# A change to a kernel

A Trainium2 kernel in raw Bass for eight cores. Each change is traced through the code before it is run; then its result is given, and at the end why.

## The inputs

The reference program's inputs, by name, type and shape, before any split over the cores:

~~~text
x: float32 [8, 256, 256]
ctx_2048: float32 [8, 1601, 256]
mask_BxS2_ff1: float32 [8, 1601]
L0_xattn_ln_w: float32 [256]
L0_xattn_ln_b: float32 [256]
L0_xattn_wq: float32 [2048, 256]
L0_xattn_wq_scale: float32 []
L0_xattn_q_in_scale: float32 [256]
L0_xattn_wqx: float32 [2048, 256]
L0_xattn_wqx_scale: float32 []
L0_xattn_qx_in_scale: float32 [256]
L0_xattn_wk: float32 [1024, 256]
L0_xattn_wk_scale: float32 []
L0_xattn_k_in_scale: float32 [256]
L0_xattn_wv: float32 [1024, 256]
L0_xattn_wv_scale: float32 []
L0_xattn_v_in_scale: float32 [256]
L0_xattn_w_kv_x: float32 [2048, 256]
L0_xattn_qln_w: float32 [128]
L0_xattn_qln_b: float32 [128]
L0_xattn_kln_w: float32 [128]
L0_xattn_kln_b: float32 [128]
L0_xattn_qxln_w: float32 [128]
L0_xattn_qxln_b: float32 [128]
L0_xattn_kxln_w: float32 [128]
L0_xattn_kxln_b: float32 [128]
L0_xattn_wproj: float32 [256, 4096]
L0_xattn_proj_w_scale: float32 []
L0_xattn_proj_in_scale: float32 []
L0_xattn_proj_smooth: float32 [4096]
L0_ffn_factors: float32 [8, 256, 256]
L0_ffn_bias: float32 [256]
L1_xattn_Wq: float32 [256, 256]
L1_xattn_bq: float32 [256]
L1_xattn_Wk: float32 [256, 256]
L1_xattn_bk: float32 [256]
L1_xattn_Wv: float32 [256, 256]
L1_xattn_bv: float32 [256]
L1_xattn_Wqf: float32 [64, 16]
L1_xattn_Wkf: float32 [64, 16]
L1_xattn_Wo: float32 [256, 256]
L1_xattn_bo: float32 [256]
L1_ffn_W_syn: float32 [1024, 256]
L1_ffn_b_syn: float32 [1024]
L1_ffn_W_out: float32 [256, 1024]
L1_ffn_b_out: float32 [256]
L1_ffn_gamma: float32 [256]
L1_ffn_beta: float32 [256]
~~~

## The kernel

This version passes the check below. Parts that the changes do not touch are left out, as marked.

~~~python
from contextlib import ExitStack
import concourse.bass as bass
from concourse import mybir
F32 = mybir.dt.float32
BF16 = mybir.dt.bfloat16
F16 = mybir.dt.float16
U16 = mybir.dt.uint16
U32 = mybir.dt.uint32
I32 = mybir.dt.int32
ALU = mybir.AluOpType
ACT = mybir.ActivationFunctionType
AX = mybir.AxisListType
CORES, P = 8, 128
S, H, T = 256, 256, 1601
NG, HPG, D = 8, 2, 128
ST, KC = S // P, H // P
# ... lines 17 to 20 left out
UNITS = 1 + HPG * ST
STEPS = NG * UNITS
TP = TT * P
WCOLS = (2 * HPG + 4) * D
WMAIN, WPROJ = KC * WCOLS, 2 * HPG * H
# ... lines 26 to 32 left out
LH, LD, LF = 16, 16, 64
VW = LD + 1
N = 1024
TOPK = int(N * (1.0 - 0.9))
TOPK_ROUNDS = -(-TOPK // 8)
VALUE_BITS = 31
SCALAR_BITS = 23
WARM, BUSY, LAST_ROUNDS = 6, [3, 3, 1, 1, 3], range(5, VALUE_BITS - SCALAR_BITS)
# ... lines 41 to 56 left out
def flat(ap):
    return ap.rearrange("p a b -> p (a b)")
def tile_rows(t):
    return P if t < TT - 1 else TAIL
class Seen:
    def __init__(self):
        self.n = {}
    def next(self, sem, by=1):
        self.n[id(sem)] = self.n.get(id(sem), 0) + by
        return self.n[id(sem)]
    def uses(self, sem):
        return self.next(sem) - 1
def build(nc, x, ctx_t, mask, wg, wp, cols, rows, ident_in, gamma, beta, factors, w_small, wf, wsyn, wout, bv_rows, out):
    es = ExitStack()
    with es:
# ... lines 72 to 75 left out
        def sem(name):
            return es.enter_context(nc.semaphore(name))
        ident, ones = sb("ident", [P, P]), sb("ones", [P, P])
# ... lines 79 to 87 left out
        b_syn_rows = sb("b_syn_rows", [P, N])
# ... lines 89 to 101 left out
        bd_sb = sb("bd_sb", [P, 2, 8 * LF])
# ... lines 103 to 115 left out
        proj_scale = sb("proj_scale", [P, NG])
        xres = sb("xres", [P, 3, ST, H])
        xn = sb("xn", [P, ST, H])
        xT_space = sb("xT_space", [P, KC * S])
        xT = xT_space[:].rearrange("p (k s) -> p k s", k=KC)
        bnst, mv = sb("bnst", [P, ST, 6]), sb("mv", [P, ST, 2])
        vare, rstd = sb("vare", [P, ST]), sb("rstd", [P, ST])
# ... lines 123 to 127 left out
        w16p = [sb(f"w16p{j}", [P, 2, WPROJ], F16) for j in range(2)]
# ... lines 129 to 146 left out
        fbf, fm = sb("fbf", [P, 2, S], BF16), sb("fm", [P, 2, S], BF16)
        fsum = xT_space[:, 0:S]
        kvT = xT_space[:, S:2 * S]
        catT = sb("catT", [P, 2, 2 * HPG, S], F16)
# ... lines 151 to 162 left out
        syn_sb = w16m[0][:].rearrange("p a n -> p (a n)").bitcast(F32).rearrange("p (k n) -> p k n", k=KC)
        wout_sb = w16m[1][:].rearrange("p a n -> p (a n)").bitcast(F32).rearrange("p (c h) -> p c h", h=H)
        small_sb = wraw[0][:, 0:2 * KC * H].rearrange("p (m k h) -> p m k h", m=2, k=KC)
        fac_sb = wraw[1][:, 0:KC * H].rearrange("p (k h) -> p k h", k=KC)
        wdump = b_syn_rows[:].bitcast(BF16)
        gammav = wraw[0][:, 2 * KC * H:2 * KC * H + H]
        betav = wraw[0][:, 2 * KC * H + H:2 * KC * H + 2 * H]
        ffn_bias_rows, bo_rows = [wraw[0][:, 2 * KC * H + n * H:2 * KC * H + (n + 1) * H] for n in (2, 3)]
        b_out_rows = bvv
        facs = nat[:, 0:8 * KC * H].rearrange("p (r n) -> p r n", r=8)
        tern = [[kx16[:, 0].rearrange("p a n -> p (a n)").bitcast(F32)[:, 0:N],
                 v32[:, 0].rearrange("p t d -> p (t d)")[:, 0:N]], [nat[:, n * N:n * N + N] for n in range(2)]]
        magnitudes = kx16[:, 0].rearrange("p a n -> p (a n)")[:, 0:2 * N].bitcast(BF16)
        lqT = stage[:, :, 0:S]
        big = early
        lqf = big[:, 0:8 * S].rearrange("p (a s) -> p a s", a=8)
        hidT = big[:, 8 * S:16 * S].rearrange("p (a s) -> p a s", a=8)
        z = big[:, 16 * S:16 * S + ST * N].rearrange("p (s n) -> p s n", s=ST)
        zw = xp[:, :, 0:N]
        den = sb("den", [P, ST * LH])
        m8 = sb("m8", [P, 8])
        bound = sb("bound", [P, 1])
        bound_bits = bound[:].bitcast(U16)
        lead, lead_next = sb("lead", [P, 1]), sb("lead_next", [P, 1])
        keys = zw[:, 0, :].bitcast(I32)
        count, step = sb("count", [P, 2]), sb("step", [P, 2])
        compared = [early[:, 24 * S:24 * S + N // 2].bitcast(BF16), pT_self[:].rearrange("p h t s -> p (h t s)")[:, 0:N // 2].bitcast(BF16)]
        yout = xn
        pS = ps("pS", [P, 4, 512])
        pT = [ps(f"pT{i}", [P, 512]) for i in range(2)]
        pO = ps("pO", [P, 512])
        pM = ps("pM", [P, 512])
        pS_all = pS[:, :, :].rearrange("p a b -> p (a b)")
        early_in, small_in, late_in = sem("early_in"), sem("small_in"), sem("late_in")
        ctx_in = [sem(f"ctx_in{k}") for k in range(KC)]
        bd_in, mask_in, syn_in, fac_in, out_sent = sem("bd_in"), sem("mask_in"), sem("syn_in"), sem("fac_in"), sem("out_sent")
        raw_in = [sem(f"raw{j}_in") for j in range(2)]
        NEARLY, NLATE = 3, 7
        pool_ok = sem("pool_ok")
        s_full, sc_full, s_free = sem("s_full"), sem("sc_full"), sem("s_free")
        t_full, t_free = [sem(f"t{i}_full") for i in range(2)], [sem(f"t{i}_free") for i in range(2)]
        kv_full, lv_full, o_full, r_full, o_free = sem("kv_full"), sem("lv_full"), sem("o_full"), sem("r_full"), sem("o_free")
        f_full, f_free = sem("f_full"), sem("f_free")
        m_full, p_full, m_free, x_free = sem("m_full"), sem("p_full"), sem("m_free"), sem("x_free")
        xvar_ready, xrstd_ready, xn_ready = sem("xvar_ready"), sem("xrstd_ready"), sem("xn_ready")
        xT_ready, xs_ready, xq_ready = sem("xT_ready"), sem("xs_ready"), sem("xq_ready")
        lsquares_ready, lsquares_full, ltop_ready, lroot_ready = [sem(n) for n in ("lsquares_ready", "lsquares_full", "ltop_ready", "lroot_ready")]
        ctx_top_ready, ctx_top_full, tops_ready, tops_full = [sem(n) for n in ("ctx_top_ready", "ctx_top_full", "tops_ready", "tops_full")]
        ctx_scaled, ctx_hi, ctx_ready = sem("ctx_scaled"), sem("ctx_hi"), sem("ctx_ready")
        small_ready, lscale_ready, ln16_ready = sem("small_ready"), sem("lscale_ready"), sem("ln16_ready")
        lk_ready, lkf_ready, lkf_used, lv_ready = sem("lk_ready"), sem("lkf_ready"), sem("lkf_used"), sem("lv_ready")
        w_scaled, w_hi, w_made, w_used = sem("w_scaled"), sem("w_hi"), sem("w_made"), sem("w_used")
        squares_ready, squares_full, wtop_ready = sem("squares_ready"), sem("squares_full"), sem("wtop_ready")
        nat_in, var_ready, norm_ready = sem("nat_in"), sem("var_ready"), sem("norm_ready")
        staged, lo_made = sem("staged"), sem("lo_made")
        max_ready, exp_done, p_ready = sem("max_ready"), sem("exp_done"), sem("p_ready")
        fq_in, fq_ready, cat_ready = sem("fq_in"), sem("fq_ready"), sem("cat_ready")
        diag_ready = sem("diag_ready")
        abs_ready, abs_scaled, fac_ready = sem("abs_ready"), sem("abs_scaled"), sem("fac_ready")
# ... lines 222 to 227 stand in the diff
        def operand(j, n):
            if n < 13:
                lo, w = [(0, 512), (512, 512), (1024, 256)][n - 10]
                return [qk16[:, j, a, lo:lo + w] for a in range(2)], w
            lo, w = 512 * (n - 13), 512 if n < 16 else P
            return [kx16[:, j, a, lo:lo + w] for a in range(2)], w
        def chunks(u):
            return [(0, 4), (4, 8)] if u == 0 else [(lo, min(lo + 4, TT)) for lo in range(0, TT, 4)]
        def turned(u, c):
            if u == 0:
                return pT[c % 2][:], flat(pT_self[:, c])
# ... lines 239 to 284 left out
        def _(sp_):
            def load_package(p):
                if p >= 2:
                    sp_.wait_ge(w_made, p - 1)
# ... lines 289 to 292 left out
            for dst, src in [(xres[:, 0, :, :], x.rearrange("(s p) h -> p s h", p=P)), (colv[:], cols), (ident[:], ident_in)]:
                sp_.dma_start(dst, src).then_inc(early_in, 16)
# ... lines 295 to 297 left out
            for dst, src in [(bvv[:], bv_rows), (mask_sb[:], mask)]:
                sp_.dma_start(dst, src).then_inc(mask_in, 16)
            for p in range(1, PACKAGES):
                load_package(p)
            sp_.wait_ge(w_used, NG)
            sp_.dma_start(syn_sb, wsyn).then_inc(syn_in, 16)
            sp_.dma_start(wout_sb, wout).then_inc(syn_in, 16)
            for n, m in enumerate((0, 3)):
                sp_.dma_start(small_sb[:, n, :, :], w_small[:, m, :, :]).then_inc(late_in, 16)
            sp_.dma_start(gammav, gamma).then_inc(late_in, 16)
            sp_.dma_start(betav, beta).then_inc(late_in, 16)
            sp_.dma_start(wraw[0][:, 2 * KC * H + 2 * H:2 * KC * H + 4 * H], rows[:, 0:2 * H]).then_inc(late_in, 16)
            sp_.dma_start(b_out_rows[:], rows[:, 2 * H:3 * H]).then_inc(late_in, 16)
            sp_.dma_start(b_syn_rows[:], rows[:, 3 * H:3 * H + N]).then_inc(late_in, 16)
            sp_.wait_ge(lo_made, 7 * NG)
# ... lines 313 to 318 left out
        def _(pool):
            seen = Seen()
            def x_rsqrt(s0=0, s1=ST):
                pool.wait_ge(xvar_ready, seen.next(xvar_ready))
                pool.tensor_tensor(vare[:, s0:s1], mv[:, s0:s1, 1], eps_col[:, s0:s1], ALU.add)
                pool.drain()
                pool.tensor_tensor(rstd[:, s0:s1], vare[:, s0:s1], half_col[:, s0:s1], ALU.pow).then_inc(xrstd_ready, 1)
            def normalise(batch):
                rows_, stats, n = [(nat[:, 0:ST * 5 * D].rearrange("p (r d) -> p r d", d=D), mv_q, ST * 5),
                                   (kn[:, 0:BATCH_A], mv_k[:, 0:BATCH_A], BATCH_A),
                                   (kn[:, BATCH_A:TT], mv_k[:, BATCH_A:TT], TT - BATCH_A)][batch]
                pool.wait_ge(var_ready, seen.next(var_ready))
# ... lines 331 to 335 left out
                pool.tensor_tensor(rows_, rows_, rstd_n[:, 0:n].unsqueeze(2).to_broadcast([P, n, D]), ALU.mult).then_inc(norm_ready, 1)
            def low_part(j, n):
                pool.wait_ge(staged, seen.next(staged))
                k = seen.n[id(staged)] - 1
                o, w = operand(j, n)
                pool.tensor_tensor(o[1], stage[:, k % 2, 0:w], o[0], ALU.subtract).then_inc(lo_made, 1)
            def round_outputs():
                k = seen.next(fq_ready) - 1
                g, h = divmod(k, 4)
                pool.wait_ge(fq_ready, k + 1)
                pool.tensor_tensor(fsum, fbf[:, k % 2, :], fm[:, k % 2, :], ALU.add)
                pool.drain()
                pool.tensor_tensor(catT[:, g % 2, h, :], fsum, fm[:, k % 2, :], ALU.subtract).then_inc(cat_ready, 1)
                pool.drain()
            def bound_by_bits():
                pool.memset(lead[:], 0.5 - 2.0 ** -(SCALAR_BITS + 1))
                pool.drain().then_inc(bound_ready, 1)
                for n in range(SCALAR_BITS):
# ... lines 354 to 356 left out
                    pool.tensor_scalar(lead[:], count[:, 0:1], N - 2 * TOPK + 1.0, lead_next[:], ALU.is_le, ALU.add).then_inc(bound_ready, 1)
# ... lines 358 to 377 left out
            normalise(1)
            low_part(0, 11)
            normalise(2)
            low_part(0, 13)
            for U in range(STEPS + 2):
# ... lines 383 to 389 stand in the diff
                    normalise(0)
                for slot in range(4):
                    for n, g in items_at(U, slot):
                        if n >= 10:
                            low_part(g % 2, n)
                if r == 4:
                    for _ in outputs_done:
                        round_outputs()
                if r == 2 and more:
                    normalise(1)
                if r == 3 and more:
                    normalise(2)
            for _ in range(2):
                for s in range(ST):
                    x_rsqrt(s, s + 1)
# ... lines 405 to 415 stand in the diff
        def _(act):
            seen = Seen()
            def copy(o, i, scale=1.0):
                return act.activation(o, i, ACT.Copy, scale=scale)
            def item(n, G, slot=0):
                j = G % 2
                bank, free = item_bank(slot, n)
                act.wait_ge(m_full, seen.next(m_full))
                if n < 2:
                    copy(flat(qn[:, n, 0:2, :]), bank[:, 0:256], gsp[:, j, 0:1])
                    i = copy(flat(qn[:, n, 2:4, :]), bank[:, 256:512], gsp[:, j, 1:2])
                    i.then_inc(free, 1)
                elif n == 2:
                    kv_ = bank.rearrange("p (s c) -> p s c", s=ST)
                    copy(qn[:, :, 4, :], kv_[:, :, 0:D], gsp[:, j, 2:3])
                    copy(v32[:, G % VALUES, TT:TT + ST, :], kv_[:, :, D:2 * D]).then_inc(free, 1)
                elif n < 10:
# ... lines 433 to 436 left out
                    copy(v32[0:m, G % VALUES, t:t + k, :], kv_[:, :, D:2 * D]).then_inc(free, 1)
                else:
# ... lines 439 to 443 left out
                    act.activation(stage[:, k % 2, 0:w], bank[:, 0:w], ACT.Identity, bias=ln16[:, 4 + c:5 + c],
                                   scale=ln16[:, c:c + 1]).then_inc(free, 1)
# ... lines 446 to 450 left out
            def weight_squares(p, cols):
# ... lines 452 to 455 left out
                for c in cols:
                    if c < 2 and p < NG:
                        part = [main[:, :, 0:6 * D], main[:, :, 6 * D:8 * D]][c]
# ... lines 459 to 466 left out
            def exps(U):
# ... lines 468 to 476 left out
                i.then_inc(s_free, 1)
                act.drain().then_inc(exp_done, 1)
            def take_turned(U, which):
                u = U % UNITS
                for c in range(len(chunks(u))):
                    if c // 2 == which:
                        full = seen.next(t_full[c % 2])
                        if not turned_by_vector(c):
                            src, dst = turned(u, c)
                            act.wait_ge(t_full[c % 2], full)
                            copy(dst, src).then_inc(t_free[c % 2], 1)
            def outputs(U, late):
                for g, h in finished_at(U, late):
                    k = seen.next(o_full) - 1
                    act.wait_ge(o_full, k + 1)
                    if k >= 2:
                        act.wait_ge(fq_ready, k - 1)
                    if h < 2:
                        copy(fq[:, k % 2, :], pO[:, 0:S], cat_scale[:, g, h:h + 1]).then_inc(o_free, 1)
# ... lines 496 to 498 left out
            def ternary(w, which, stages):
                inverse = absum[:, 2 + which:3 + which]
                work = [(ACT.Identity, dict(scale=inverse, bias=round_cols[:, 0:1])), (ACT.Identity, dict(bias=round_cols[:, 1:2])),
                        (ACT.Sign, {})]
                for n in stages:
                    func, kw = work[n]
                    for half in range(2):
                        dst = tern[which][half]
                        act.activation(dst, dst if n else w[:, half * N:half * N + N], func, **kw)
                    act.drain()
                if stages[-1] == len(work) - 1:
                    act.sem_inc(tern_made, 1)
            def x_transposed():
                for s in range(ST):
                    act.wait_ge(t_full[s], seen.next(t_full[s]))
                    copy(xT[:, :, s * P:s * P + P], pT[s][:, 0:KC * P].rearrange("p (k s) -> p k s", k=KC)).then_inc(t_free[s], 1)
# ... lines 515 to 517 left out
            for h in range(8):
                act.dma_start(bd_sb[LD * h:LD * h + LD, :, LF * h:LF * h + LF], wf).then_inc(bd_in, 16)
# ... lines 520 to 525 left out
            act.wait_ge(t_full[0], seen.next(t_full[0]))
# ... lines 527 to 536 left out
            for c in range(4):
                act.wait_ge(s_full, seen.next(s_full))
# ... lines 539 to 542 left out
                i.then_inc(s_free, 1)
# ... lines 544 to 548 left out
            for t in range(TT + 2):
                if t < TT:
# ... lines 551 to 554 left out
                    act.activation(lkfb[t % 2][0:m, :].rearrange("p (o r n) -> p r o n", o=KC, r=4),
                                   pS[0:m, :, 0:S].rearrange("p r (o n) -> p r o n", o=KC), ACT.Relu).then_inc(f_free, 1)
# ... lines 557 to 572 left out
            for U in range(STEPS + 1):
                G, r = divmod(U, UNITS)
                turns = 0 < U <= STEPS
# ... lines 576 to 580 left out
                if U < STEPS and r not in EXPS_LATE:
                    exps(U)
                for n, g in items_at(U, 1):
                    item(n, g, 1)
                if U < STEPS and r in EXPS_LATE:
                    exps(U)
# ... lines 587 to 593 stand in the diff
                if 0 < U < STEPS:
                    take_turned(U - 1, 1)
                for n, g in items_at(U, 3):
                    item(n, g, 3)
                if r in (1, 2) and G + 3 < PACKAGES:
                    weight_squares(G + 3, [[0], [1, 2]][r - 1])
                if G == NG - 1 and r == 1:
                    act.wait_ge(syn_in, 16 * 2)
                    for n, w in enumerate((syn_sb, wout_sb)):
# ... lines 603 to 609 stand in the diff
            ternary(flat(wout_sb), 1, [2])
            x_transposed()
            for o in range(KC):
                act.wait_ge(s_full, seen.next(s_full))
                act.activation(lqT[:, o, :], pS[:, 2 + o, 0:S], ACT.Identity, bias=col["bq"][:, o:o + 1]).then_inc(s_free, 1)
# ... lines 615 to 621 stand in the diff
            act.wait_ge(keys_ready, 1)
            for n in range(SCALAR_BITS):
                act.wait_ge(bound_ready, n + 1)
                act.activation(compared[0], keys, ACT.Sign, bias=lead[:], scale=-(2.0 ** -(SCALAR_BITS - n)), accum_out=count[:, 0:1])
                act.drain().then_inc(counted, 1)
            for f in range(4):
                act.wait_ge(t_full[f % 2], seen.next(t_full[f % 2]))
                s = 1 - f // 2
                act.activation(hidT[:, 4 * (f % 2):4 * (f % 2) + 4, s * P:s * P + P],
                               pT[f % 2][:].rearrange("p (c s) -> p c s", c=4), ACT.Relu).then_inc(t_free[f % 2], 1)
                act.drain().then_inc(hidT_ready, 1)
        @block.tensor
        def _(pe):
            seen = Seen()
            turned_at = {}
            def reuse(free):
                before = seen.uses(free)
                if before:
                    pe.wait_ge(free, before)
            def product(o, pairs, first=True, last=True, lax=False):
                for n, (a, b) in enumerate(pairs):
                    i = pe.matmul(o, a, b, start=first and n == 0, stop=last and n == len(pairs) - 1, skip_group_check=lax)
                return i
# ... lines 645 to 652 left out
            def item(n, G, slot=0, in_use=False):
# ... lines 654 to 656 left out
                if n == 0:
                    pe.wait_ge(w_made, G + 1)
                if n in (10, 13, 15):
                    pe.wait_ge(norm_ready, 3 * G + {10: 1, 13: 2, 15: 3}[n])
                bank, free = item_bank(slot, n)
                if in_use:
                    pe.wait_ge(s_free, seen.n[id(s_free)])
# ... lines 664 to 734 left out
            def outputs(U, late):
                for g, h, part, after in outputs_at(U):
# ... lines 737 to 748 left out
                    else:
                        tiles = {HALF[0]: range(0, TT // 2), HALF[1]: range(TT // 2, TT)}.get(part, range(TT))
                        i = product(pO[:, s0 * P:s1 * P], [(v32[0:tile_rows(t), g % VALUES, t, :],
                                                            pT_cross[0:tile_rows(t), h - 2, t, s0 * P:s1 * P])
                                                           for t in tiles], first=part != HALF[1], last=part != HALF[0])
                        if part not in (HALF[0], TILE[0]):
                            pe.wait_ge(diag_ready, 2 * HPG * g + 2 * (h - 2) + ST)
                            for s in range(ST):
                                i = pe.matmul(pO[:, S + s * P:S + s * P + P], ones[:], diag[:, 2 * (h - 2) + s, :], start=True, stop=True,
                                              skip_group_check=True)
                    if part not in (HALF[0], TILE[0]):
                        i.then_inc(o_full, 1)
            def project(g):
                pe.wait_ge(cat_ready, 4 * (g + 1))
                pe.wait_ge(w_made, g + 3)
                reuse(m_free)
                wp_ = w16p[g % 2][:].rearrange("p a (c h) -> p a c h", h=H)
                for s in range(ST):
# ... lines 767 to 772 stand in the diff
                for _ in range(n):
                    pe.matmul(pS[:, 3, :] if bank is None else bank, ident[:], bd_sb[:, 1, :], start=True, stop=True)
            def turn_tiles(ready):
                for s in range(ST):
                    pe.wait_ge(ready, seen.next(ready))
                    reuse(t_free[s])
# ... lines 779 to 790 stand in the diff
            pe.matmul(pM[:, 0:2], ones[:], lsquares[:], start=True, stop=True).then_inc(lsquares_full, 1)
            pe.wait_ge(xn_ready, seen.next(xn_ready))
            turn_x(xn)
            pe.wait_ge(ctx_top_ready, 1)
            pe.matmul(pO[:, 0:1], ones[:], wmax[:, 0, 0:1], start=True, stop=True).then_inc(ctx_top_full, 1)
            pe.wait_ge(bd_in, 16 * 8)
            stay_busy(WARM)
            pe.wait_ge(small_ready, 1)
            for c in range(4):
                if seen.next(s_free) > 2:
                    pe.wait_ge(s_free, c - 1)
                n = min(512, T - 512 * c)
                pe.wait_ge(ctx_ready, min(c, 2) + 1)
                for o in range(KC):
                    i = product(pS[:, 2 * (c % 2) + o, 0:n], [ab for k in range(KC) for ab in three(
                        [small16[:, a, 0, k, o * P:o * P + P] for a in range(2)], [ctx16[:, a, k, 512 * c:512 * c + n] for a in range(2)])])
                i.then_inc(s_full, 1)
            pe.wait_ge(tops_ready, 1)
            pe.matmul(pM[:, 0:16], ones[:], wmax[:, 2:4, :].rearrange("p k c -> p (k c)"), start=True, stop=True).then_inc(tops_full, 1)
# ... lines 810 to 860 left out
            for U in range(STEPS + 1):
# ... lines 862 to 875 left out
                if U in (0, 2):
                    stay_busy(2, pT[1][:], t_free[1])
                for n, g in items_at(U, 2):
                    item(n, g, 2, in_use=r != 0 and U < STEPS)
                if 0 < U < STEPS:
                    turn(U - 1, 1)
                if r == 4 and 1 <= G < NG - 1:
                    project(G - 1)
                for n, g in items_at(U, 3):
                    item(n, g, 3)
                if U == 0:
                    turn_key_values()
                if G == NG - 1 and r == 2:
                    pe.wait_ge(abs_ready, 1)
# ... lines 890 to 899 stand in the diff
            stay_busy(BUSY[1])
            turn_tiles(xn_ready)
            reuse(s_free)
            seen.next(s_free)
            for s in range(ST):
                pe.wait_ge(xT_ready, seen.next(xT_ready))
                for o in range(KC):
                    i = product(pS[:, 2 + o, s * P:s * P + P], [(small_sb[:, 0, k, o * P:o * P + P], xT[:, k, s * P:s * P + P]) for k in range(KC)])
# ... lines 908 to 919 stand in the diff
            pe.wait_ge(lqf_ready, 2)
            reuse(s_free)
            for s in range(ST):
# ... lines 923 to 930 stand in the diff
            turn_tiles(xn_ready)
            pe.wait_ge(syn_ready, 1)
            reuse(s_free)
# ... lines 934 to 941 stand in the diff
                    stay_busy(2 if n == 0 and k < TOPK_ROUNDS - 1 else 1)
                for f in range(2):
                    pe.wait_ge(hid_ready, 2 * n + f + 1)
                    reuse(t_free[f])
                    for c in range(4):
                        i = pe.transpose(pT[f][:, c * P:c * P + P], zw[:, s, (4 * f + c) * P:(4 * f + c + 1) * P], ident[:])
                    i.then_inc(t_full[f], 1)
                pe.wait_ge(wout_ready, 1)
                bank, free = [(pO, o_free), (pM, m_free)][n]
                reuse(free)
                y = bank[:, 0:H]
                for c in range(N // P):
                    if c % 4 == 0:
                        pe.wait_ge(hidT_ready, 2 * n + c // 4 + 1)
                    i = pe.matmul(y, hidT[:, c, s * P:s * P + P], wout_sb[:, c, :], start=(c == 0), stop=(c == N // P - 1))
                i.then_inc(y_full, 1)
        @block.vector
        def _(dve):
            seen = Seen()
            def ts(o, i, s1, op0, s2=None, op1=None):
                if op1 is None:
                    return dve.tensor_scalar(o, i, s1, None, op0)
                return dve.tensor_scalar(o, i, s1, s2, op0, op1)
            def statistics_x(src):
# ... lines 966 to 970 left out
                dve.drain().then_inc(xvar_ready, 1)
# ... lines 972 to 974 left out
            def apply_x(src, dst):
                dve.wait_ge(xrstd_ready, seen.next(xrstd_ready))
# ... lines 977 to 1019 left out
            def split_weights(p, piece=None, hi_by_scalar=False, last=True):
# ... lines 1021 to 1031 left out
                if last:
                    dve.drain().then_inc(w_made, 1)
            def statistics(batch):
                rows_, st, m_ = [([qn[:, s, h, :] for s in range(ST) for h in range(5)], bnst_q, mv_q),
                                 ([kn[:, t, :] for t in range(BATCH_A)], bnst_k[:, 0:BATCH_A], mv_k[:, 0:BATCH_A]),
                                 ([kn[:, t, :] for t in range(BATCH_A, TT)], bnst_k[:, BATCH_A:TT], mv_k[:, BATCH_A:TT])][batch]
                dve.wait_ge(nat_in, seen.next(nat_in))
# ... lines 1039 to 1054 left out
            def probabilities(U):
# ... lines 1056 to 1060 left out
                if u == 0:
                    for v in range(n):
                        part = xp[:, b, v * S:v * S + S]
                        i = ts(part, part, rinv[:, b, v:v + 1], ALU.mult)
                    i.then_inc(p_ready, 1)
                else:
                    if U > UNITS:
                        dve.wait_ge(o_full, 4 * (U // UNITS - 1) + (u - 1) // 2 + 3)
                    ts(diag[:, u - 1, :], ident[:], rinv[:, b, 0:1], ALU.mult).then_inc(diag_ready, 1)
            def take_turned(U, which):
                u = U % UNITS
                for c in range(len(chunks(u))):
                    if c // 2 == which:
                        full = seen.next(t_full[c % 2])
                        if turned_by_vector(c):
                            src, dst = turned(u, c)
                            dve.wait_ge(t_full[c % 2], full)
                            dve.tensor_copy(dst, src).then_inc(t_free[c % 2], 1)
            def exponents(dst, src):
                ts(dst.bitcast(U16), src.bitcast(U16), 0x7F80, ALU.bitwise_and)
                dve.drain()
                return ts(dst, dst, 2.0 ** -6, ALU.max, 1.5 * 2.0 ** 20, ALU.mult)
            def quantise(U, late):
                for g, h in finished_at(U, late):
                    k = seen.next(fq_in) - 1
                    dve.wait_ge(fq_in, k + 1)
                    if h >= 2:
                        dve.tensor_tensor(fq[:, k % 2, :], pO[:, S:2 * S], fraw[:, k % 2, :], ALU.mult).then_inc(o_free, 1)
                        dve.drain()
                    if k >= 2:
# ... lines 1091 to 1097 stand in the diff
                    i = dve.scalar_tensor_tensor(out=xres[:, 0, s, :], in0=pM[:, s * H:s * H + H], scalar=proj_scale[:, g:g + 1],
                                                 in1=xres[:, 0, s, :], op0=ALU.mult, op1=ALU.add)
                i.then_inc(m_free, 1)
            dve.wait_ge(early_in, 16 * NEARLY)
            dve.wait_ge(pool_ok, 1)
            layernorm(xres[:, 0, :, :], xn)
            statistics_x(xn)
# ... lines 1105 to 1108 left out
            ts(ltop[:], pM[:, 0:2], TINY, ALU.max).then_inc(ltop_ready, 1)
            apply_x(xn, xn)
            dve.sem_inc(xn_ready, 1)
# ... lines 1112 to 1128 left out
            def small_parts(c):
# ... lines 1130 to 1132 left out
                dve.scalar_tensor_tensor(out=lo, in0=stage[:, c, :], scalar=linv[:, 2 + c:3 + c], in1=hi,
                                         op0=ALU.mult, op1=ALU.subtract).then_inc(small_ready, 1)
# ... lines 1135 to 1152 left out
            def fp8_tokens(c):
# ... lines 1154 to 1160 left out
                dve.tensor_tensor(flat(xq[:, c, :, :]), fsum0, fm0[:, c, :], ALU.subtract).then_inc(xq_ready, 1)
# ... lines 1162 to 1192 left out
            def linear_values(t):
                m = tile_rows(t)
                dve.wait_ge(lv_full, t + 1)
                dve.scalar_tensor_tensor(out=lv[0:m, t, :, 0:LD], in0=pO[0:m, 0:H].rearrange("p (h c) -> p h c", h=LH),
                                         scalar=lscale[0:m, 1:2], in1=bvv[0:m, :].rearrange("p (h c) -> p h c", h=LH),
                                         op0=ALU.mult, op1=ALU.add).then_inc(o_free, 1)
# ... lines 1199 to 1230 left out
            def key_value_blocks():
# ... lines 1232 to 1235 left out
                i.then_inc(o_free, 1)
                dve.drain().then_inc(kvbd_ready, 1)
            def sum_factors():
                dve.wait_ge(fac_in, 16)
                facf = flat(fac_sb)
                dve.tensor_tensor(facf, facs[:, 0, :], facs[:, 1, :], ALU.add)
                for n in range(2, 8):
                    dve.drain()
                    dve.tensor_tensor(facf, facf, facs[:, n, :], ALU.add)
                dve.drain()
                ts(facf, facf, 8.0 ** -0.5, ALU.mult)
                dve.drain().then_inc(fac_ready, 1)
            def ternary_less(w, which):
                dve.wait_ge(tern_made, which + 1)
                for half in range(2):
                    part = w[:, half * N:half * N + N]
# ... lines 1252 to 1262 stand in the diff
                turns = 0 < U <= STEPS
                if U < STEPS:
                    maxima(U)
                if r == 0 and G < NG:
                    weight_root(G + 2, pS[:, 2, 0:3])
# ... lines 1268 to 1271 left out
                if U == STEPS:
                    sum_factors()
                quantise(U, 0)
                if r == 0 and G < NG:
                    package_scales(G + 2)
                if r in PIECES and G < NG:
                    split_weights(G + 2, PIECES[r], last=r == 4)
# ... lines 1279 to 1291 left out
                if G == NG - 1 and r == 2:
                    dve.wait_ge(p_full, seen.next(p_full))
                    ts(absum[:, 0:2], pM[:, 0:2], 1.0 / (N * H), ALU.mult).then_inc(m_free, 1)
                    dve.drain()
                    ts(absum[:, 2:4], absum[:, 0:2], 1e-8, ALU.add)
# ... lines 1297 to 1299 left out
            def normed(src, s):
                dve.bn_stats(bnst[:, s, :], src[:, s, :])
                dve.drain()
                dve.bn_aggr(mv[:, s, :], bnst[:, s, :])
                dve.drain().then_inc(xvar_ready, 1)
            def apply_norm(src):
                for s in range(ST):
                    dve.wait_ge(xrstd_ready, seen.next(xrstd_ready))
                    ts(xn[:, s, :], src[:, s, :], mv[:, s, 0:1], ALU.subtract, rstd[:, s:s + 1], ALU.mult)
                    dve.drain().then_inc(xn_ready, 1)
            def add_rows(dst, src, rows_):
# ... lines 1311 to 1338 stand in the diff
                num = pS[:, s, 0:LH * VW].rearrange("p (h c) -> p h c", h=LH)
                ts(den_[:, s, :], num[:, :, LD], 1e-8, ALU.add)
                dve.drain()
                dve.reciprocal(den_[:, s, :], den_[:, s, :])
                dve.drain()
                i = dve.tensor_tensor(xn[:, s, :].rearrange("p (h c) -> p h c", h=LH), num[:, :, 0:LD],
                                      den_[:, s, :].unsqueeze(2).to_broadcast([P, LH, LD]), ALU.mult)
# ... lines 1346 to 1367 stand in the diff
                dve.max(m8[:], left)
                dve.drain().then_inc(round_done, 1)
                if r < TOPK_ROUNDS - 1:
# ... lines 1371 to 1376 stand in the diff
            dve.drain()
            for bit in reversed(range(VALUE_BITS - SCALAR_BITS)):
                dve.tensor_scalar(compared[1], z[:, 0, :], bound[:], None, ALU.is_ge, ALU.add, accum_out=count[:, 1:2])
                dve.drain()
                ts(step[:, 1:2], count[:, 1:2], TOPK - 0.5, ALU.is_lt, -float(1 << bit), ALU.mult)
                dve.drain().then_inc(round_done, 1)
                dve.scalar_tensor_tensor(out=bound_bits[:, 0:1], in0=bound_bits[:, 0:1], scalar=float((1 << bit) >> 1), in1=step[:, 1:2],
                                         op0=ALU.add, op1=ALU.add)
                dve.drain()
            hidden(0, bound[:])
            for n, s in enumerate((1, 0)):
                y = xres[:, 0, s, :]
                dve.wait_ge(y_full, n + 1)
                dve.tensor_tensor(y, (pO if n == 0 else pM)[:, 0:H], xres[:, 1, s, :], ALU.add)
                dve.drain()
                dve.bn_stats(bnst[:, s, :], y)
                dve.drain()
                dve.bn_aggr(mv[:, s, :], bnst[:, s, :])
                dve.drain().then_inc(xvar_ready, 1)
                ts(y, y, mv[:, s, 0:1], ALU.subtract)
                dve.drain()
                dve.wait_ge(xrstd_ready, seen.next(xrstd_ready))
                dve.scalar_tensor_tensor(out=y, in0=y, scalar=rstd[:, s:s + 1], in1=gammav, op0=ALU.mult, op1=ALU.mult)
                dve.drain()
                dve.tensor_tensor(yout[:, s, :], y, xres[:, 2, s, :], ALU.add).then_inc(out_ready, 1)
# ... lines 1402 to 1446 left out
~~~

## The check

Each version is built for the chip and then run in the instruction-level simulator with its race detector on. The run must end, and the outputs must be finite and agree with the reference within bounds. A version can fail by a data race, a semaphore race, a deadlock, NaN or inf, wrong values, a read of memory that it has not written, or a refusal by the build. The simulator fills memory that was never written with NaN and refuses most reads of bytes that still belong to an earlier tile.

## Change 1, to the kernel above

~~~diff
--- before.py
+++ after.py
@@ -222,6 +222,7 @@
         tern_made, syn_ready, wout_ready = sem("tern_made"), sem("syn_ready"), sem("wout_ready")
         lq_ready, lqf_ready, kvbd_ready, att_ready = sem("lq_ready"), sem("lqf_ready"), sem("kvbd_ready"), sem("att_ready")
         kvT_ready, kvT_full = sem("kvT_ready"), sem("kvT_full")
+        xres_ready, cat_last = sem("xres_ready"), sem("cat_last")
         z_full, hid_ready, hidT_ready, out_ready = sem("z_full"), sem("hid_ready"), sem("hidT_ready"), sem("out_ready")
         keys_ready, counted, bound_ready, round_done = sem("keys_ready"), sem("counted"), sem("bound_ready"), sem("round_done")
         y_full = sem("y_full")
@@ -383,7 +384,7 @@
                 G, r = divmod(U, UNITS)
                 more = G + 1 < NG
                 outputs_done = finished_at(U - 1, 0) + finished_at(U - 1, 1) if U else []
-                if r != 4:
+                if r != 4 and U <= STEPS:
                     for _ in outputs_done:
                         round_outputs()
                 if r == 1 and more:
@@ -405,11 +406,6 @@
             for s in range(ST):
                 x_rsqrt(s, s + 1)
             bound_by_bits()
-            pool.wait_ge(xn_ready, 1 + 3 * ST)
-            pool.wait_ge(late_in, 16 * NLATE)
-            for s in range(ST):
-                pool.tensor_tensor(xres[:, 2, s, :], xres[:, 2, s, :], betav, ALU.add)
-            pool.drain()
             x_rsqrt(1, 2)
             x_rsqrt(0, 1)
         @block.scalar
@@ -587,7 +583,7 @@
                 if U == STEPS:
                     take_turned(U - 1, 1)
                     act.wait_ge(abs_scaled, 1)
-                    ternary(flat(syn_sb), 0, range(2))
+                    ternary(flat(syn_sb), 0, [0])
                 outputs(U, 1)
                 for n, g in items_at(U, 2):
                     item(n, g, 2)
@@ -603,7 +599,7 @@
                         act.activation(magnitudes, flat(w), ACT.Abs, accum_out=absum[:, 4 + n:5 + n])
                         act.drain()
                     act.sem_inc(abs_ready, 1)
-            ternary(flat(syn_sb), 0, [2])
+            ternary(flat(syn_sb), 0, [1, 2])
             act.wait_ge(fac_ready, 1)
             ternary(flat(wout_sb), 1, range(2))
             x_transposed()
@@ -615,7 +611,7 @@
                 act.drain().then_inc(lq_ready, 1)
             for o in range(KC):
                 act.wait_ge(s_full, seen.next(s_full))
-                act.activation(flat(lqf[:, 4 * o:4 * o + 4, :]), flat(pS[:, 2 * o:2 * o + 2, :]), ACT.Relu).then_inc(s_free, 1)
+                act.activation(lqf[:, 4 * o:4 * o + 4, :], pS[:, :, (1 - o) * S:(1 - o) * S + S], ACT.Relu).then_inc(s_free, 1)
                 act.drain().then_inc(lqf_ready, 1)
             x_transposed()
             x_transposed()
@@ -767,6 +763,20 @@
                     i = product(pM[:, s * H:s * H + H], [(catT[:, g % 2, c, s * P:s * P + P], wp_[:, a, c, :])
                                                          for c in range(2 * HPG) for a in range(2)])
                 i.then_inc(p_full, 1)
+            def project_last(g):
+                wp_ = w16p[g % 2][:].rearrange("p a (c h) -> p a c h", h=H)
+                last = 2 * HPG - 1
+                def heads(s, part):
+                    return product(pS[:, 0, s * H:s * H + H], [(catT[:, g % 2, c, s * P:s * P + P], wp_[:, a, c, :]) for c in part for a in range(2)],
+                                   first=part[0] == 0, last=part[-1] == last, lax=True)
+                reuse(s_free)
+                pe.wait_ge(cat_ready, 4 * g + last)
+                pe.wait_ge(w_made, g + 3)
+                for s in range(ST):
+                    heads(s, range(last))
+                pe.wait_ge(cat_last, 1)
+                for s in range(ST):
+                    heads(s, [last]).then_inc(p_full, 1)
             def stay_busy(n, bank=None, free=s_free):
                 if id(free) in seen.n:
                     pe.wait_ge(free, seen.n[id(free)])
@@ -779,12 +789,17 @@
                     for k in range(KC):
                         i = pe.transpose(pT[s][:, k * P:k * P + P], xn[:, s, k * P:k * P + P], ident[:])
                     i.then_inc(t_full[s], 1)
+            def carry(src, more=()):
+                for s in range(ST):
+                    pe.wait_ge(xres_ready, seen.next(xres_ready))
+                    bank, free = [(pO, o_free), (pM, m_free)][s]
+                    reuse(free)
+                    product(bank[:, 0:H], [(ident[:], a) for a in (xres[:, src, s, :], *more)], last=False, lax=True)
             def by_tokens(weights):
                 for s in range(ST):
                     pe.wait_ge(xT_ready, seen.next(xT_ready))
-                    bank, free = [(pO, o_free), (pM, m_free)][s]
-                    reuse(free)
-                    product(bank[:, 0:H], [(xT[:, k, s * P:s * P + P], weights[:, k, :]) for k in range(KC)]).then_inc(r_full, 1)
+                    product([pO, pM][s][:, 0:H], [(xT[:, k, s * P:s * P + P], weights[:, k, :]) for k in range(KC)],
+                            first=False, lax=True).then_inc(r_full, 1)
             pe.wait_ge(early_in, 16 * NEARLY)
             pe.wait_ge(pool_ok, 1)
             pe.wait_ge(lsquares_ready, 1)
@@ -890,10 +905,9 @@
                     reuse(m_free)
                     pe.matmul(pM[:, 0:2], ones[:], absum[:, 4:6], start=True, stop=True).then_inc(p_full, 1)
             project(NG - 2)
-            stay_busy(1)
-            project(NG - 1)
-            stay_busy(BUSY[0])
+            project_last(NG - 1)
             pe.wait_ge(late_in, 16 * NLATE)
+            carry(0, [ffn_bias_rows])
             turn_tiles(xn_ready)
             pe.wait_ge(fac_ready, 1)
             by_tokens(fac_sb)
@@ -908,12 +922,13 @@
                     if s == ST - 1:
                         i.then_inc(s_full, 1)
             for p in range(LH // 2):
-                if p % 4 == 0:
-                    pe.wait_ge(lq_ready, p // 4 + 1)
+                o, r = divmod(p, 4)
+                if r == 0:
+                    pe.wait_ge(lq_ready, o + 1)
                     seen.next(s_free)
-                i = pe.matmul(pS[:, p // 2, (p % 2) * S:(p % 2) * S + S], bd_sb[:, 0, (p % 4) * P:(p % 4) * P + P], lqT[:, p // 4, :],
-                              start=True, stop=True)
-                if p % 4 == 3:
+                i = pe.matmul(pS[:, r, (1 - o) * S:(1 - o) * S + S], bd_sb[32 * r:32 * r + 32, 0, r * P:r * P + P], lqT[32 * r:32 * r + 32, o, :],
+                              start=True, stop=True, skip_group_check=True)
+                if r == 3:
                     i.then_inc(s_full, 1)
             stay_busy(BUSY[2], pM[:], m_free)
             pe.wait_ge(kvbd_ready, 1)
@@ -923,8 +938,7 @@
                 for p in range(LH // 2):
                     i = pe.matmul(pS[:, s, p * 2 * VW:(p + 1) * 2 * VW], lqf[:, p, s * P:s * P + P], kvbd[:, p, :], start=True, stop=True)
                 i.then_inc(sc_full, 1)
-            for _ in range(BUSY[3]):
-                pe.matmul(pS[:, 3, :], ident[:], bd_sb[:, 1, :], start=True, stop=True)
+            carry(1)
             turn_tiles(att_ready)
             by_tokens(small_sb[:, 1])
             stay_busy(BUSY[4])
@@ -934,8 +948,7 @@
             for s in range(ST):
                 pe.wait_ge(xT_ready, seen.next(xT_ready))
                 for c in range(2):
-                    i = product(pS[:, 2 * s + c, :], [(xT[:, k, s * P:s * P + P], syn_sb[:, k, 512 * c:512 * c + 512]) for k in range(KC)])
-                i.then_inc(z_full, 1)
+                    product(pS[:, 2 * s + c, :], [(xT[:, k, s * P:s * P + P], syn_sb[:, k, 512 * c:512 * c + 512]) for k in range(KC)]).then_inc(z_full, 1)
             for n, s in enumerate((1, 0)):
                 for k in range(TOPK_ROUNDS) if n == 0 else LAST_ROUNDS:
                     pe.wait_ge(round_done, n * TOPK_ROUNDS + k + 1)
@@ -1091,7 +1104,14 @@
                         dve.wait_ge(cat_ready, k - 1)
                     ts(fbf[:, k % 2, :], fq[:, k % 2, :], FP8_MAX, ALU.min, -FP8_MAX, ALU.max)
                     dve.drain()
-                    exponents(fm[:, k % 2, :], fbf[:, k % 2, :]).then_inc(fq_ready, 1)
+                    i = exponents(fm[:, k % 2, :], fbf[:, k % 2, :])
+                    if U < STEPS or not late:
+                        i.then_inc(fq_ready, 1)
+                    else:
+                        dve.drain()
+                        dve.tensor_tensor(kvT, fbf[:, k % 2, :], fm[:, k % 2, :], ALU.add)
+                        dve.drain()
+                        dve.tensor_tensor(catT[:, g % 2, h, :], kvT, fm[:, k % 2, :], ALU.subtract).then_inc(cat_last, 1)
             def accumulate(g):
                 dve.wait_ge(p_full, seen.next(p_full))
                 for s in range(ST):
@@ -1252,11 +1272,12 @@
                     dve.scalar_tensor_tensor(out=tern[which][half], in0=tern[which][half], scalar=absum[:, which:which + 1], in1=part,
                                              op0=ALU.mult, op1=ALU.subtract)
                 dve.drain()
-            def straight_through(w, which, done):
-                for half in range(2):
+            def straight_through(w, which, halves, done=None):
+                for half in halves:
                     part = w[:, half * N:half * N + N]
-                    dve.tensor_tensor(part, part, tern[which][half], ALU.add)
-                dve.drain().then_inc(done, 1)
+                    i = dve.tensor_tensor(part, part, tern[which][half], ALU.add)
+                if done is not None:
+                    dve.drain().then_inc(done, 1)
             for U in range(STEPS + 1):
                 G, r = divmod(U, UNITS)
                 more = G + 1 < NG
@@ -1311,28 +1332,35 @@
                 for s in range(ST):
                     dve.tensor_tensor(dst[:, s, :], src[:, s, :], rows_[:], ALU.add)
                 dve.drain()
-            def residual(dst, src):
-                for s in range(ST):
-                    bank, free = [(pO, o_free), (pM, m_free)][s]
+            def residual(dst, rows_):
+                banks = [(pO[:, 0:H], o_free), (pM[:, 0:H], m_free)]
+                for s, (bank, free) in enumerate(banks):
                     dve.wait_ge(r_full, seen.next(r_full))
-                    dve.tensor_tensor(xres[:, dst, s, :], bank[:, 0:H], xres[:, src, s, :], ALU.add).then_inc(free, 1)
+                    dve.bn_stats(bnst[:, s, :], bank)
                     dve.drain()
-                    normed(xres[:, dst], s)
-                apply_norm(xres[:, dst])
+                    dve.bn_aggr(mv[:, s, :], bnst[:, s, :])
+                    dve.drain().then_inc(xvar_ready, 1)
+                for s, (bank, free) in enumerate(banks):
+                    dve.wait_ge(xrstd_ready, seen.next(xrstd_ready))
+                    ts(xn[:, s, :], bank, mv[:, s, 0:1], ALU.subtract, rstd[:, s:s + 1], ALU.mult)
+                    dve.drain().then_inc(xn_ready, 1)
+                for s, (bank, free) in enumerate(banks):
+                    dve.tensor_tensor(xres[:, dst, s, :], bank, rows_, ALU.add).then_inc(free, 1)
+                dve.drain().then_inc(xres_ready, ST)
             accumulate(NG - 2)
-            ternary_less(flat(syn_sb), 0)
-            accumulate(NG - 1)
-            dve.drain()
             for s in range(ST):
+                dve.wait_ge(p_full, seen.next(p_full))
+                i = dve.scalar_tensor_tensor(out=xres[:, 0, s, :], in0=pS[:, 0, s * H:s * H + H], scalar=proj_scale[:, NG - 1:NG],
+                                             in1=xres[:, 0, s, :], op0=ALU.mult, op1=ALU.add)
+                if s == ST - 1:
+                    i.then_inc(s_free, 1)
+                dve.drain().then_inc(xres_ready, 1)
                 normed(xres[:, 0], s)
             apply_norm(xres[:, 0])
             dve.wait_ge(late_in, 16 * NLATE)
-            add_rows(xres[:, 0, :, :], xres[:, 0, :, :], ffn_bias_rows)
-            residual(1, 0)
-            add_rows(xres[:, 1, :, :], xres[:, 1, :, :], bo_rows)
-            straight_through(flat(syn_sb), 0, syn_ready)
-            ternary_less(flat(wout_sb), 1)
-            straight_through(flat(wout_sb), 1, wout_ready)
+            residual(1, bo_rows)
+            ternary_less(flat(syn_sb), 0)
+            straight_through(flat(syn_sb), 0, range(2), syn_ready)
             den_ = den[:].rearrange("p (s h) -> p s h", s=ST)
             for s in range(ST):
                 dve.wait_ge(sc_full, STEPS + 1 + s)
@@ -1346,22 +1374,27 @@
                 if s == ST - 1:
                     i.then_inc(s_free, 1)
                 dve.drain().then_inc(att_ready, 1)
-            residual(2, 1)
+            residual(2, betav)
             add_rows(xres[:, 1, :, :], xn, b_out_rows)
-            def biased(s):
-                dve.wait_ge(z_full, s + 1)
-                i = dve.tensor_tensor(z[:, s, :], flat(pS[:, 2 * s:2 * s + 2, :]), b_syn_rows[:], ALU.add)
-                if s == ST - 1:
-                    i.then_inc(s_free, 1)
-                dve.drain()
+            ternary_less(flat(wout_sb), 1)
+            def biased(s, key=False):
+                for c in range(2):
+                    dve.wait_ge(z_full, 2 * s + c + 1)
+                    half = slice(512 * c, 512 * c + 512)
+                    i = dve.tensor_tensor(z[:, s, half], pS[:, 2 * s + c, :], b_syn_rows[:, half], ALU.add)
+                    if s == ST - 1 and c == 1:
+                        i.then_inc(s_free, 1)
+                    dve.drain()
+                    if key:
+                        ts(keys[:, half], z[:, 0, half].bitcast(I32), VALUE_BITS - SCALAR_BITS, ALU.arith_shift_right)
             def hidden(s, least):
                 for f in range(2):
                     lo, hi = f * N // 2, (f + 1) * N // 2
                     dve.scalar_tensor_tensor(out=zw[:, s, lo:hi], in0=z[:, s, lo:hi], scalar=least, in1=z[:, s, lo:hi],
                                              op0=ALU.is_ge, op1=ALU.mult).then_inc(hid_ready, 1)
-            biased(0)
-            ts(keys, z[:, 0, :].bitcast(I32), VALUE_BITS - SCALAR_BITS, ALU.arith_shift_right)
+            biased(0, key=True)
             dve.drain().then_inc(keys_ready, 1)
+            straight_through(flat(wout_sb), 1, [0])
             biased(1)
             for r in range(TOPK_ROUNDS):
                 left = z[:, 1, :] if r == 0 else zw[:, 1, :]
@@ -1371,6 +1404,7 @@
                     dve.match_replace(zw[:, 1, :], m8[:], left, -3.0e38)
                     dve.drain()
             hidden(1, m8[:, (TOPK - 1) % 8:(TOPK - 1) % 8 + 1])
+            straight_through(flat(wout_sb), 1, [1], wout_ready)
             dve.wait_ge(bound_ready, SCALAR_BITS + 1)
             LOW = VALUE_BITS - SCALAR_BITS
             ts(bound[:].bitcast(U32), lead[:], 2.0 ** LOW, ALU.mult, 2.0 ** (LOW - 1), ALU.add)
~~~

### Trace

1. Hunks in order.
- New semaphores `xres_ready`, `cat_last`.
- Pool skips `round_outputs` at U = STEPS+1.
- Pool drops the `betav` add on `xres[:,2]` with its `xn_ready` and `late_in` waits.
- Act: `ternary(flat(syn_sb), 0, ...)` is split as [0] then [1, 2]. `lqf` is read from `pS[:, :, (1-o)*S ...]`, four banks at once.
- PE: new `project_last` into `pS[:,0]`. New `carry` into pO/pM. `by_tokens` accumulates onto it. The feature matmuls use 32-row operands and banks r = 0..3. `z_full` is incremented per bank.
- DVE: the last head is rounded on DVE through `kvT` into `catT`, giving `cat_last`. `straight_through` takes halves. `residual` reads PSUM directly. The last accumulate reads `pS[:,0]`. `biased` works in halves.

2. Does the skipped Pool trip leave a head unrounded? STEPS = 8*5 = 40. The last unit's outputs finish at U = 40, where DVE's `U < STEPS or not late` is false for late=1, so DVE writes `catT` and increments `cat_last`. Pool then owes 4*8-1 = 31 heads. PE waits `cat_ready` at `4 * g + last` = 28+3 = 31. `finished_at` is left out, so which list holds head 3 cannot be read; the unit layout (diag `2*(h-2)+s`, units 3 and 4 for head 3) fits exactly one head at U = 40. The counts agree under that reading.

3. Are DVE's scratch and target free? For k = 31, `dve.wait_ge(cat_ready, k - 1)` = 30 covers Pool's use of buffer slot 1 by k = 29. Pool's `fsum` is `xT_space[:, 0:S]` while `kvT` is `xT_space[:, S:2*S]`, so they are disjoint. Act next writes `xT` only after `t_full`, which follows `xn_ready`, after several DVE drains. All operands are SBUF and the dtypes match Pool's form. This part closes.

4. `reuse(s_free)` in `project_last`: it adds one use and waits for all earlier ones. DVE pays one increment at `if s == ST - 1: i.then_inc(s_free, 1)`. `p_full` gets two increments and DVE takes two `seen.next` waits. Nothing hangs here.

5. What do the matmul flags of `project_last` do? Bank: `pS[:, 0, s * H:s * H + H]`, H = 256 fp32. s=0 is columns 0..255 and s=1 is columns 256..511, together one 2 KiB bank, all four quadrants. By hand:
- `heads(0, range(3))`: `first=part[0] == 0` is True, so the first of 6 matmuls has start=True. It clears the bank's bits, writes columns 0..255 and sets their bits. The other five add. The partial holds heads 0..2.
- `heads(1, range(3))`: `part[0] == 0` is again True, so start=True again. The Trainium skill's PSUM page says such a matmul clears the written-bits of the whole 2 KiB bank on the quadrants it writes, not only its own columns. Columns 0..255 keep their data but lose their bits. Columns 256..511 get theirs.
- wait `cat_last` >= 1.
- `heads(0, [3])`: `part[0] == 0` is False, start=False. The a=0 matmul meets clear bits on columns 0..255 and overwrites, and a=1 adds. Result: head 3 only.
- `heads(1, [3])`: its bits are set, so it adds. Result: heads 0..3, correct.
The old `project` also used one bank for both s, but there each s finished before the next start, so nothing was added afterwards. `lax=True` passes `skip_group_check=True`, which silences the group check rather than altering the flags.

6. Where does the loss go? DVE computes `xres[:, 0, 0, :]` += `proj_scale` * `pS[:, 0, 0:H]`. Tokens 0..127 lose heads 0, 1 and 2 of group 7. The value then passes through the norm, `carry(0, ...)`, the factor product, attention, and a top-102 selection. Nothing recomputes it. The numbers are finite and wrong for half the tokens.

7. Is there a bank conflict in the same place? `heads(0, [3]).then_inc(p_full, 1)` releases DVE to read `pS[:,0,0:256]` while PE issues the two s=1 matmuls into the same bank. The columns are disjoint, and nothing orders the read against those writes. The skill states that different engines in one bank and quadrant collide even at disjoint columns. The overlap depends on time, since s=1 needs only two 256-column matmuls after the increment. This is a real exposure, possible rather than certain.

8. The feature matmuls have the same shape of exposure: at o=0, r=3 PE writes bank 3 columns 256..511 after `lq_ready` 1, while Act may be reading `pS[:, 3, 0:S]` for o=1. At o=1 PE writes columns 0..255 while Act may be reading columns 256..511. No bytes overlap: `(1 - o) * S` gives o=0 the upper half, and o=1 waits for `lq_ready` 2. The row tiles r go to separate banks. Block r of `bd_sb` has rows 32r..32r+31 (two 16-row heads) and columns 128r..128r+127, all its nonzeros, so K=32 gives the same product.

9. Does `carry` repeat the bits fault? s=0 goes to pO and s=1 to pM, which are separate banks. `ident` times `xres` starts with start=True, and `by_tokens` has `first=False`. `turn_tiles` between them writes pT. `stay_busy(BUSY[2], pM[:], m_free)` precedes `carry(1)`, which restarts the bank. The sums hold. `xres_ready` reaches 1, 2, then 4 from `then_inc(xres_ready, ST)`, against PE waits 1..4. `ffn_bias_rows` is covered by PE's `late_in` wait.

10. `residual` reads at most one PSUM tensor per instruction. `xvar_ready` is paid for s=0, 1 and Pool's x_rsqrt trips are three pairs for three norms, then `x_rsqrt(1, 2)` and `x_rsqrt(0, 1)`. `betav` is covered by DVE's own `late_in` wait, and `residual(2, betav)` now adds it on DVE, which makes the removed Pool block unnecessary.

11. Tail: the `tern` scratch for `wout` is in `nat`, guarded by Act's `fac_ready` wait. `ternary_less(..., 1)` waits `tern_made` 2. Half 0 is added before the rounds and half 1 before `wout_ready`, with a drain. PE waits `wout_ready` after `hid_ready`, and DVE needs nothing from PE in between, so there is no cycle. `z_full` waits 1..4 match four increments.

12. Weighing: the cleared written-bits of `pS[:,0]` are met on every schedule, with no error raised, and leave the first token tile without three heads of the last group. The shared-bank read in step 7 is close in time but depends on overlap, and would give B if it were reported. The forecast is finite wrong values.

Verdict before the run: it gives wrong values (chance of passing: 4 in 100).

### Result

The version failed with a data race.

~~~text
PsumBankConflict: PSUM bank conflict (core 0): DVE READ(pS) and the earlier PE WRITE(pS) both use PSUM bank 0, partitions 0-31, and nothing orders them: the earlier instruction is PE instruction #2907 and engine DVE is only synchronized with PE instructions through #2905.
Prior Instruction I-5765 :  PE Matmult out=[dt.float32@pS_set+256:[[2048, 128], [1, 256]]] in=[dt.float16@w16p1_set+1792:[[2048, 128], [1, 256]], dt.float16@catT_set+1920:[[2048, 128], [1, 128]]] start_tensor_calc=False stop_tensor_calc=True tile_size=(128, 128) tile_position=(0, 0)  update:S[p_full]++1
Current Instruction I-7755 : DVE TensorScalarPtr wait:S[p_full]>=9 out=[dt.float32@xres_set:[[1536, 128], [1, 256]]] in=[dt.float32@pS_set:[[2048, 128], [1, 256]], dt.float32@proj_scale_set+7:[[8, 128], [1, 1]], dt.float32@xres_set:[[1536, 128], [1, 256]]] op0=AluOpType.mult reverse0=False op1=AluOpType.add reverse1=False apply_transpose=False is_tensor_scalar_addr=False is_scalar_tensor_tensor=True is_tensor_tensor_scan=False negate_second_output=False 
~~~

## Trying a fix

Step 7 found this: PE #2907 writes `pS_set+256` in bank 0, while DVE I-7755, ordered through #2905, reads the lower half. One bank per `s` separates them and preserves the bits of step 5. Step 8's feature matmuls share banks likewise, so PE needs waits on `lq_ready` and `lqf_ready`.

~~~diff
--- before.py
+++ after.py
@@ -768,5 +768,5 @@
                 last = 2 * HPG - 1
                 def heads(s, part):
-                    return product(pS[:, 0, s * H:s * H + H], [(catT[:, g % 2, c, s * P:s * P + P], wp_[:, a, c, :]) for c in part for a in range(2)],
+                    return product(pS[:, s, 0:H], [(catT[:, g % 2, c, s * P:s * P + P], wp_[:, a, c, :]) for c in part for a in range(2)],
                                    first=part[0] == 0, last=part[-1] == last, lax=True)
                 reuse(s_free)
@@ -927,4 +927,8 @@
                     pe.wait_ge(lq_ready, o + 1)
                     seen.next(s_free)
+                    if o:
+                        pe.wait_ge(lqf_ready, 1)
+                if p == 3:
+                    pe.wait_ge(lq_ready, KC)
                 i = pe.matmul(pS[:, r, (1 - o) * S:(1 - o) * S + S], bd_sb[32 * r:32 * r + 32, 0, r * P:r * P + P], lqT[32 * r:32 * r + 32, o, :],
                               start=True, stop=True, skip_group_check=True)
@@ -1351,5 +1355,5 @@
             for s in range(ST):
                 dve.wait_ge(p_full, seen.next(p_full))
-                i = dve.scalar_tensor_tensor(out=xres[:, 0, s, :], in0=pS[:, 0, s * H:s * H + H], scalar=proj_scale[:, NG - 1:NG],
+                i = dve.scalar_tensor_tensor(out=xres[:, 0, s, :], in0=pS[:, s, 0:H], scalar=proj_scale[:, NG - 1:NG],
                                              in1=xres[:, 0, s, :], op0=ALU.mult, op1=ALU.add)
                 if s == ST - 1:
~~~

Banks 0 and 1 of `pS` each hold one token tile, so no start clears the other's bits and DVE reads a bank PE has finished. Bank 3 is written after Act's last `lqT` read, and `o = 1` starts after Act has read the four banks. Act needs only the first `s_full` for `lqf_ready` 1, so no cycle arises. The `s_free` count is unchanged. The remaining risk is another fault later in the tail or an unprinted use of a bank. Chance of passing: 82 in 100.

The patched version failed with a data race.

~~~text
RaceCondition: Single-core race (core 0)
READ(xres) without proper synchronization with prior op WRITE(xres) which is DVE instruction #1101, but this READ is only synchronized with DVE instructions through #1100.
Prior Instruction I-7754 : DVE TensorScalarPtr wait:S[p_full]>=8 out=[dt.float32@xres_set:[[1536, 128], [1, 256]]] in=[dt.float32@pM_set:[[512, 128], [1, 256]], dt.float32@proj_scale_set+6:[[8, 128], [1, 1]], dt.float32@xres_set:[[1536, 128], [1, 256]]] op0=AluOpType.mult reverse0=False op1=AluOpType.add reverse1=False apply_transpose=False is_tensor_scalar_addr=False is_scalar_tensor_tensor=True is_tensor_tensor_scan=False negate_second_output=False 
[cut]
~~~

### A second try, on top of the first

The bank conflict on `pS` is gone; a race it hid now shows. Prior I-7754, DVE #1101, waits `p_full` >= 8: it is the `s = 0` write of `accumulate(NG - 2)` to `xres[:, 0, 0, :]`, from `pM` with `proj_scale` column 6. The reader is cut. By the printed code it is likely the `s = 0` `scalar_tensor_tensor` of group 7, which takes the same rows as `in1` and knows DVE only through #1100. The old `ternary_less(flat(syn_sb), 0)` between the two accumulates ended in `dve.drain()`. Change 1 moved it behind `residual(1, bo_rows)` and put nothing in its place. `p_full` orders PE before DVE, not DVE against itself. A drain after `accumulate(NG - 2)` completes both its writes. The other printed tail reads of DVE results follow drains.

~~~diff
--- before.py
+++ after.py
@@ -1353,4 +1353,5 @@
                 dve.drain().then_inc(xres_ready, ST)
             accumulate(NG - 2)
+            dve.drain()
             for s in range(ST):
                 dve.wait_ge(p_full, seen.next(p_full))
~~~

The drain lets both token tiles of group 6 land in `xres[:, 0]` before group 7 reads and rewrites them; each later write is drained before its norm. It waits on no other engine and changes no count, so it adds no deadlock. What remains is a fault further down the tail, in `carry`, the regrouped feature products, or the moved `ternary_less` and `straight_through` calls, whose printed orders and counts close. Chance of passing: 80 in 100.

The patched version passed the check.

The run confirms the separate banks and the `dve.drain()` after `accumulate(NG - 2)`: both reports are gone and the outputs agree. It does not prove the waits on `lq_ready` and `lqf_ready`, which no run tested alone, and the patched version was not run on a chip. The patch cures both faults. It gives up the overlap of PE's `o = 1` writes with Act's `lqf` read for `o = 0`, and of PE's `r = 3` write for `o = 0` with Act's last `lqT` read. The drain could also end `accumulate`.

## Why change 1 failed

The Trainium skill's PSUM page gives the deciding rule: accesses of two engines must be ordered by bank and quadrant, not by address. The old `project` also packed both tiles into one bank, but raised `p_full` once, after both.

The second fault falls under the rule of the skill's VectorE page: program order does not make a read after a write on the same engine safe, so the two updates of one row block need a drain or a semaphore between them. The reader's line is cut from the message; that it is the update of group 7 is inferred from the code. That page also measured that one intervening Vector instruction removed the stale read, and the `s = 1` update of group 6 lies between these two, so the report shows a missing order rather than a stale value seen on a chip.

A chip can be harmed by the first fault: by the PSUM page an actual overlap raises the collision error and can corrupt the read, even at disjoint columns. Whether the two overlap there was not run.

The trace in hindsight. Step 7 had the right pair but ended "possible rather than certain", and step 12 ranked it below wrong values because it "depends on overlap". The printed check runs a race detector, which objects to a missing order, and the order is missing on every schedule. The conflict therefore stops the run before any output is compared.

The lost written-bits of step 5 follow from the skill page, but were not run to a comparison. The patched version lacks that fault, since each tile has its own bank.

Step 8 closed on "No bytes overlap", against the rule step 7 had just used. Both pairs that it named share a bank without order. They are likely further conflicts, but no run reported them, and the patched version orders both.

No step listed the drain lost when `ternary_less(flat(syn_sb), 0)` moved from between the two accumulates. Step 4 counted `p_full` and closed on "Nothing hangs here", but a count that balances says nothing of DVE's order against its own earlier write.

To carry over. When a completion increment is split per tile, check that the tiles still being written lie in other PSUM banks, or other quadrants, than the tile released. Count a missing order as certain for a race detector even where the overlap in time is only possible. When a call is moved, check whether a drain inside it ordered the lines that stood around it.
